# A change to a kernel

A Trainium2 kernel in raw Bass. Each change is traced through the code before it is run; then its result is given, and at the end why.

## The inputs

From the reference program:

~~~python
kernel_name = 'mk_recurrent_d2_jaxref_r4_09f4bf'
~~~

The reference program's inputs, by name, type and shape:

~~~text
L0_attn_x: float32 [4, 1024, 256]
L0_attn_h_filter: float32 [4, 256]
L0_attn_g_filter: float32 [4, 256]
L0_attn_h_synth: float32 [4, 256]
L0_attn_g_synth: float32 [4, 256]
L0_attn_norm_gamma: float32 [256]
L0_attn_norm_beta: float32 [256]
L0_ffn_w1_w: float32 [1024, 256]
L0_ffn_w1_s: float32 [1024]
L0_ffn_w2_w: float32 [1024, 256]
L0_ffn_w2_s: float32 [1024]
L0_ffn_h1_w: float32 [1024, 1024]
L0_ffn_h1_s: float32 [1024]
L0_ffn_h2_w: float32 [1024, 1024]
L0_ffn_h2_s: float32 [1024]
L0_ffn_w3_w: float32 [256, 1024]
L0_ffn_w3_s: float32 [256]
L1_attn_ln1_g: float32 [256]
L1_attn_ln1_b: float32 [256]
L1_attn_Wd: float32 [256, 256]
L1_attn_bd: float32 [256]
L1_attn_Wbc: float32 [32, 256]
L1_attn_bbc: float32 [32]
L1_attn_A_log: float32 [256, 16]
L1_attn_D: float32 [256]
L1_attn_ln2_g: float32 [256]
L1_attn_ln2_b: float32 [256]
L1_attn_W1: float32 [1024, 256]
L1_attn_b1: float32 [1024]
L1_attn_W2: float32 [256, 1024]
L1_attn_b2: float32 [256]
L1_ffn_norm_weight: float32 [256]
L1_ffn_gate_weight: bfloat16 [8, 256]
L1_ffn_gate_bias: bfloat16 [8]
L1_ffn_mlp1_weight: bfloat16 [8, 512, 256]
L1_ffn_mlp1_bias: bfloat16 [8, 512]
L1_ffn_mlp2_weight: bfloat16 [8, 256, 256]
L1_ffn_mlp2_bias: bfloat16 [8, 256]
~~~

## The kernel

This version passes the check below. Parts that the changes do not touch are left out, as marked.

~~~python
from contextlib import ExitStack
import concourse.bass as bass
from concourse import mybir
F32 = mybir.dt.float32
F32R = mybir.dt.float32r
F16 = mybir.dt.float16
BF16 = mybir.dt.bfloat16
ALU = mybir.AluOpType
ACT = mybir.ActivationFunctionType
AX_X = mybir.AxisListType.X
P = 128
B, L, D = 4, 1024, 256
KD = D // P
F = 1024
KF = F // P
N = 512
NC = L // N
NS = 16
# ... lines 19 to 27 left out
PACK = {}
# ... lines 29 to 40 left out
LB_STEPS = 3
# ... lines 42 to 48 stand in the diff
LAG = 2
# ... lines 50 to 60 stand in the diff
    @property
    def batch(self):
        return self.per * self.unit
# ... lines 64 to 66 left out
    def at(self, b, k):
        return (b + 1 + self.layer) * self.batch + k * self.unit
class Wave:
    def __init__(self, tag, place, at, y0, sqb, rsb, xr):
        half, quarter = N, N // 2
# ... lines 72 to 94 left out
def build(nc, a):
    ctx = ExitStack()
    with ctx:
# ... lines 98 to 109 left out
        gx = sb("gx", [P, KD, L], F32)
        x2 = sb("x2", [P, KD, L], F32)
# ... lines 112 to 133 left out
        eps = sb("eps", [P, 1], F32)
# ... lines 135 to 165 left out
        wave = Wave("", r1, 0, 43008, 33792, 18432, 38912)
# ... lines 167 to 177 left out
        rsm = r1("rsm", 45056, [P, N], F32)
        xrms = r1("xrms", 47104, [P, KD, N], F32)
        sq2 = r1("sq2", 40960, [P, KD, N], F32)
        rs3 = r1("rs3", 49152, [P, N], F32)
# ... lines 182 to 199 left out
        psy, psf = ps("psy"), ps("psf")
        psu = ctx.enter_context(nc.psum_tensor("psu", [P, 4, N], F32))
        psg, psb = psu[:, 0:2], psu[:, 2:4]
# ... lines 203 to 209 left out
        def chunk(t, c):
            return t[:, :, c * N:(c + 1) * N]
# ... lines 212 to 216 left out
        lf_bank = [psy[:, 0], psf[:, 0]]
# ... lines 218 to 225 left out
        signals_early, signals_late = [], []
        signals = signals_late
        layer = 0
        def sig(name, per, unit=1):
            s = Signal(ctx.enter_context(nc.semaphore(name)), layer, per, unit)
            signals.append(s)
            return s
        def one(name):
            return ctx.enter_context(nc.semaphore(name))
        packs_in = one("packs_in")
        w12_in = one("w12_in")
        h1_in = one("h1_in")
        h2_in = one("h2_in")
# ... lines 239 to 258 left out
        h_f = sig("h_f", NC * KF)
# ... lines 260 to 262 left out
        g1_f = sig("g1_f", NC * KF)
# ... lines 264 to 266 left out
        g2_f = sig("g2_f", NC * KF)
# ... lines 268 to 290 left out
        xr_in = sig("xr_in", NC, 16)
# ... lines 292 to 298 stand in the diff
        le_var = sig("le_var", NC)
# ... lines 300 to 322 left out
        lf_var = sig("lf_var", NC)
        lf_ln = sig("lf_ln", NC)
        lf_rstd = sig("lf_rstd", NC)
        lf_step = sig("lf_step", 2 * NC)
# ... lines 327 to 334 left out
        m_ms = sig("m_ms", NC)
        m_rms = sig("m_rms", NC)
        m_ln = sig("m_ln", NC)
# ... lines 338 to 347 left out
        Q = NC * NQ
        p1_mm = sig("p1_mm", Q)
        gmin_done = sig("gmin_done", Q)
        lin_done = sig("lin_done", Q)
        sg_done = sig("sg_done", Q)
        scaled = sig("scaled", Q)
        af_done = sig("af_done", Q)
# ... lines 355 to 359 left out
        moe_g = sig("moe_g", NC)
# ... lines 361 to 372 stand in the diff
        ends = [0]
# ... lines 374 to 382 stand in the diff
                      for task in range(3 * KF) for half in range(2)]
            return [(task, half) for at, task, half in starts if lo <= at < hi]
        @block.sync
        def _(sp):
            for s in signals_early + signals_late:
                sp.sem_inc(s.sem, s.start)
            def load_x(b, row):
                for c in range(NC):
                    sp.wait_ge(y_done.sem, y_done.at(b - 1, 1))
                    sp.dma_start(xn_chunk(c), a["x"][row][:, :, c * N:(c + 1) * N]).then_inc(x_in[c].sem, 16)
            def load_hidden(b):
                sp.wait_ge(head_done.sem, head_done.at(b, NC))
                sp.wait_ge(c_mm.sem, c_mm.at(b, NS))
                sp.dma_start(wf1[:], a["wf1"]).then_inc(wf1_in.sem, 16)
            def load_experts(b):
                sp.wait_ge(y_acc.sem, y_acc.at(b, NC * NS))
                sp.dma_start(mw1[:], a["mlp1_w"]).then_inc(mw_in.sem, 16)
                sp.dma_start(mw2[:], a["mlp2_w"]).then_inc(mw_in.sem, 16)
            def load_residual(b, row, w):
                for c in range(NC):
                    if w is wave:
                        sp.wait_ge(gate0.sem, gate0.at(b, NC))
                        sp.wait_ge(nf_done.sem, nf_done.at(b - 1, NC))
                    else:
# ... lines 407 to 416 stand in the diff
            sp.dma_start(gbias[:], a["gate_b"]).then_inc(packs_in, 16)
            load_x(0, 0)
            sp.wait_ge(h2_in, 16)
            sp.dma_start(wf2[:], a["wf2"]).then_inc(wl1_in, 16)
# ... lines 421 to 458 stand in the diff
            pool.dma_start(w2[:], a["w2"]).then_inc(w12_in, 16)
# ... lines 460 to 488 left out
            def ffn_task(b, c, task):
                kind, m = divmod(task, KF)
                k = c * KF + m
                if kind == 0:
                    pool.wait_ge(h_hi.sem, h_hi.at(b, k + 1))
                    pool.tensor_tensor(hp[:, 1, m], tf[:, m % 2], hp[:, 0, m], ALU.subtract)\
                        .then_inc(h_lo.sem, 1)
                elif kind == 2:
                    pool.wait_ge(g2_hi.sem, g2_hi.at(b, k + 1))
                    pool.tensor_tensor(g2p[:, m % 2, 1], tf[:, m % 2], g2p[:, m % 2, 0].bitcast(F32),
                                       ALU.subtract).then_inc(g2_lo.sem, 1)
# ... lines 500 to 544 left out
            def batch(b0, b1, last=False):
# ... lines 546 to 554 left out
                ahead = 0 if b0 is not None else b1
# ... lines 556 to 571 left out
                gated_out(b1, 1, ahead)
# ... lines 573 to 585 stand in the diff
            lo, hi = PACK["A_log"]
            act.activation(aneg[:], pk[:, lo:hi].rearrange("p (t n) -> p t n", t=KD), ACT.Exp)\
                .then_inc(act_const, 1)
            def split_input(b, c):
# ... lines 590 to 592 left out
                act.activation(xp[:, 0], xn_chunk(c), ACT.Copy).then_inc(li_hi.sem, 1)
# ... lines 594 to 606 left out
            def ffn_task(b, c, task):
                kind, m = divmod(task, KF)
# ... lines 609 to 653 left out
            def l0_gate(b, c):
                act.wait_ge(w3_mm.sem, w3_mm.at(b, (c + 1) * KF))
                act.wait_ge(y_acc.sem, y_acc.at(b - 1, (c + 1) * NS))
                for t in range(KD):
                    last = act.activation(gx[:, t, c * N:(c + 1) * N], psy[:, t], ACT.Silu,
                                          scale=col("w3_s", t))
                last.then_inc(gate0.sem, 1)
# ... lines 661 to 670 left out
            def lb_square(b, c, w):
                act.wait_ge(lb_cen.sem, lb_cen.at(b, c + 1))
                act.wait_ge(lb_var.sem, lb_var.at(b, c))
                act.activation(w.sqb[:], chunk(w.y0, c), ACT.Square).then_inc(lb_sq.sem, 1)
            def lb_root(b, c, w):
                act.wait_ge(lb_var.sem, lb_var.at(b, c + 1))
                act.wait_ge(lb_step.sem, lb_step.at(b, LB_STEPS * c))
# ... lines 678 to 687 stand in the diff
                    act.wait_ge(f2_mm.sem, f2_mm.at(b - 1, NC * KF))
# ... lines 689 to 691 left out
            def head_root(b, c):
# ... lines 693 to 697 left out
                act.activation(delta[c][:], delta[c][:], ACT.Exp, scale=-0.5).then_inc(le_rstd.sem, 1)
            def head_b16(b, c):
# ... lines 700 to 702 left out
            def softplus(b, c):
# ... lines 704 to 722 left out
            def lf_square(b, c, beside):
                act.wait_ge(lf_cen.sem, lf_cen.at(b, c + 1))
                if c == 0:
                    act.wait_ge(out_sent.sem, out_sent.at(b - 1, NC))
                    if beside:
                        act.wait_ge(h_f.sem, h_f.at(b + 1, NC * KF))
                else:
                    act.wait_ge(lf_var.sem, lf_var.at(b, c))
                act.activation(sq2[:], nrm[c][:], ACT.Square).then_inc(lf_sq.sem, 1)
            def lf_root(b, c):
                act.wait_ge(lf_var.sem, lf_var.at(b, c + 1))
                act.wait_ge(lf_step.sem, lf_step.at(b, 2 * c))
# ... lines 735 to 740 stand in the diff
# ... lines 741 to 745 left out
            def expert_square(b, c):
                if c == 0:
                    act.wait_ge(le_xb.sem, le_xb.at(b, NC))
                    act.wait_ge(lf_var.sem, lf_var.at(b, NC))
                else:
                    act.wait_ge(m_ms.sem, m_ms.at(b, c))
                act.activation(sqm[:], chunk(xb, c), ACT.Square).then_inc(m_sq.sem, 1)
            def expert_root(b, c):
                act.wait_ge(m_ms.sem, m_ms.at(b, c + 1))
                act.wait_ge(m_step.sem, m_step.at(b, c))
                act.activation(rsm[:], psg[:, 1], ACT.Ln, bias=eps[:]).then_inc(m_ln.sem, 1)
                act.wait_ge(m_ln.sem, m_ln.at(b, c + 1))
                act.activation(rsm[:], rsm[:], ACT.Exp, scale=-0.5).then_inc(m_rms.sem, 1)
# ... lines 759 to 765 left out
            def expert_high(b, r):
# ... lines 767 to 769 left out
                act.activation(ap2[r % NA][:, 0], gate[:, r % NG], ACT.Copy).then_inc(ahi_done.sem, 1)
            def expert_gate(b, c):
                act.wait_ge(moe_s.sem, moe_s.at(b, c + 1))
                if c >= 1:
                    act.wait_ge(out_m.sem, out_m.at(b, c))
                act.activation(gate1[:], sum16[:], ACT.Silu).then_inc(moe_g.sem, 1)
            def opening():
                for c in range(NC):
                    for n in range(NS):
                        if c == 0:
# ... lines 780 to 795 stand in the diff
# ... lines 796 to 799 left out
# ... lines 800 to 806 stand in the diff
            def batch(b0, b1, last=False):
                for c in range(NC):
# ... lines 809 to 811 left out
                    for n in range(NS):
# ... lines 813 to 819 left out
                        if b0 is not None and c == 0:
                            for at, piece in ((LI_SQ_AT, l0_square), (LI_VAR_AT, l0_std), (LI_SPLIT_AT, split_input)):
# ... lines 822 to 833 stand in the diff
                            if n == 7:
# ... lines 835 to 869 stand in the diff
# ... lines 870 to 872 left out
                        if b0 is not None:
                            for at, piece, c in ((2, lb_square, 0), (4, lb_root, 0), (8, lb_square, 1),
                                                 (10, lb_root, 1)):
# ... lines 876 to 882 stand in the diff
# ... lines 883 to 888 left out
                    expert_gate(b1, 1)
            act.wait_ge(dve_const, DVE_CONST)
            l0_square(0, 0)
# ... lines 892 to 904 stand in the diff
# ... lines 905 to 907 left out
            def l0_mean(b, c):
# ... lines 909 to 911 left out
                else:
                    pe.wait_ge(h_f.sem, h_f.at(b, c * KF))
# ... lines 914 to 917 left out
            def ffn_half(b, c, task, half):
                kind, m = divmod(task, KF)
                k = c * KF + m
                cols = slice(m * P, (m + 1) * P)
                if kind == 0:
                    bank = psf if m % 2 == 0 else psy
                    if half == 1:
                        pass
                    elif m == 0 and c == 0:
                        pe.wait_ge(scaled.sem, scaled.at(b - 2, Q))
# ... lines 928 to 933 stand in the diff
                    elif m == 1 and c == 0:
                        pe.wait_ge(lin_done.sem, lin_done.at(b - 2, Q))
                    elif m == 1:
                        pe.wait_ge(gate0.sem, gate0.at(b, c))
                    else:
                        pe.wait_ge(silu_a.sem, silu_a.at(b, k - 1))
                        pe.wait_ge(h_f.sem, h_f.at(b, k - 1))
# ... lines 941 to 949 left out
                if kind == 1:
# ... lines 951 to 973 stand in the diff
                pe.wait_ge(g2_lo.sem, g2_lo.at(b, k + 1))
                if k == 0:
                    pe.wait_ge(w3_in, 16)
                elif m == 0:
                    pe.wait_ge(lf_ln.sem, lf_ln.at(b - 1, 1))
                for t in range(KD):
                    for part in range(2):
                        last = pe.matmul(psy[:, t], w3[:, m, t * P:(t + 1) * P], g2p[:, m % 2, part],
                                         start=(m == 0 and part == 0), stop=(m == KF - 1 and part == 1))
                last.then_inc(w3_mm.sem, 1)
# ... lines 984 to 1063 left out
            def lf_average(b, c, beside):
                pe.wait_ge(y_acc.sem, y_acc.at(b, (c + 1) * NS))
                if c == 0:
                    pe.wait_ge(head_done.sem, head_done.at(b, NC))
                    if beside:
                        pe.wait_ge(h_f.sem, h_f.at(b + 1, NC * KF))
                elif beside:
                    pe.wait_ge(g2_f.sem, g2_f.at(b + 1, NC * KF))
                average(lf_bank[c], chunk(so, c)).then_inc(lf_mean.sem, 1)
# ... lines 1073 to 1164 left out
            def opening():
                for c in range(NC):
                    for n in range(NS):
# ... lines 1168 to 1170 left out
                                    piece(0, 1)
# ... lines 1172 to 1177 stand in the diff
                                piece(0, wave0)
                        if c == 1:
                            for at, piece, k in ((11, lb_average, 0), (12, lb_variance, 0), (13, lb_average, 1),
# ... lines 1181 to 1187 stand in the diff
                l0_var(1, 0)
            def batch(b0, b1, last=False):
                for c in range(NC):
                    for n in range(NS):
                        if b1 is not None:
                            spread_b(b1, c, n)
# ... lines 1194 to 1199 stand in the diff
                            for at, piece in ((LI_AT, l0_mean), (LI_VAR_AT, l0_var)):
# ... lines 1201 to 1207 left out
                        if b1 is not None and c == 1:
                            if n == 4:
                                lf_average(b1, 0, b0 is not None)
                            if n == 7:
                                lf_variance(b1, 0)
# ... lines 1213 to 1223 stand in the diff
                        if k == RMS_AT:
                            expert_mean(b1, 0)
                        if k == RMS1_AT:
# ... lines 1227 to 1234 left out
                        if k == TURN_AT:
                            expert_turn(b1, 0)
                        if k == TURN1_AT:
# ... lines 1238 to 1243 stand in the diff
                    expert_spread(b1, 0, ahead)
# ... lines 1245 to 1268 left out
            opening()
# ... lines 1270 to 1282 stand in the diff
            def const(ins):
# ... lines 1284 to 1300 left out
            for j, name in enumerate(("h_synth", "g_synth")):
                lo, hi = PACK[name]
# ... lines 1303 to 1346 left out
            def wavelets_and_attention(b, b1, w, beside=None):
# ... lines 1348 to 1370 left out
                def taps(name, t):
                    lo, _ = PACK[name]
# ... lines 1373 to 1385 left out
                half, quarter = L // 2, L // 4
                for buf, width in ((w.l1b, half), (w.h1b, half), (w.h2b, quarter), (w.low2, quarter), (w.low1, half)):
                    for side in (0, width + 1):
# ... lines 1389 to 1403 stand in the diff
                step(dve.tensor_reduce(w.zs[:], w.q0[:], AX_X, ALU.add))
                settle(0)
# ... lines 1406 to 1417 stand in the diff
                settle(0)
                step(dve.reciprocal(w.rden[:], w.rden[:]))
# ... lines 1420 to 1454 left out
            def lb_scale(b, c, w):
                dve.wait_ge(lb_rstd.sem, lb_rstd.at(b, c + 1))
                dve.tensor_tensor(chunk(w.y0, c), chunk(w.y0, c), both(w.rsb[:]), ALU.mult).then_inc(lb_step.sem, 1)
                dve.wait_ge(lb_step.sem, lb_step.at(b, LB_STEPS * c + 1))
                for t in range(KD):
                    part = w.y0[:, t, c * N:(c + 1) * N]
                    dve.tensor_scalar(part, part, col("gamma", t), col("beta", t), ALU.mult, ALU.add)\
                        .then_inc(lb_step.sem, 1)
            def head_center(b, c):
                dve.wait_ge(le_mean.sem, le_mean.at(b, c + 1))
                if c == 1:
                    dve.wait_ge(le_copy.sem, le_copy.at(b, c + 1))
                dve.tensor_tensor(xc[c], chunk(gx, c), both(hb[c]), ALU.subtract).then_inc(le_cen.sem, 1)
            def head_step(b, c, at, ins):
                ins.then_inc(le_step.sem, 1)
                dve.wait_ge(le_step.sem, le_step.at(b, LE_STEPS * c + at))
            def head_norm(b, c):
                dve.wait_ge(le_rstd.sem, le_rstd.at(b, c + 1))
                if c == 0:
                    dve.wait_ge(x2n.sem, x2n.at(b, NC))
# ... lines 1475 to 1495 left out
            def head_softplus(b, c):
                dve.wait_ge(z_ln.sem, z_ln.at(b, c + 1))
                head_step(b, c, 9, dve.scalar_tensor_tensor(delta[c][:], zt[:], 0.0, delta[c][:],
                                                            ALU.max, ALU.add))
            def head_late(b, c):
                dve.wait_ge(le_xb.sem, le_xb.at(b, c + 1))
                dve.wait_ge(le_copy.sem, le_copy.at(b, c + 1))
                for t in range(KD):
                    last = dve.scalar_tensor_tensor(gx[:, t, c * N:(c + 1) * N], xn1[c][:, t], col("D", t),
                                                    xc[c][:, t], ALU.mult, ALU.add)
                head_step(b, c, LE_STEPS, last)
                dve.tensor_tensor(chunk(so, c), delta[c][:], xn1[c], ALU.mult).then_inc(head_done.sem, 1)
# ... lines 1508 to 1532 left out
            def lf_center(b, c):
                dve.wait_ge(lf_mean.sem, lf_mean.at(b, c + 1))
                if c == 0:
                    dve.wait_ge(da_done.sem, da_done.at(b, NS))
                else:
                    dve.wait_ge(da_done.sem, da_done.at(b, NC * NS))
                dve.tensor_tensor(nrm[c][:], chunk(so, c), both(lf_bank[c]), ALU.subtract)\
                    .then_inc(lf_cen.sem, 1)
            def lf_scale(b, c):
                dve.wait_ge(lf_rstd.sem, lf_rstd.at(b, c + 1))
                dve.tensor_tensor(nrm[c][:], nrm[c][:], both(rs3[:]), ALU.mult).then_inc(lf_step.sem, 1)
                dve.wait_ge(lf_step.sem, lf_step.at(b, 2 * c + 1))
                for t in range(KD):
                    last = dve.tensor_scalar(nrm[c][:, t], nrm[c][:, t], col("ln2_g", t), col("ln2_b", t),
                                             ALU.mult, ALU.add)
                last.then_inc(lf_step.sem, 1)
            def block_out(b, c):
                dve.wait_ge(f2_mm.sem, f2_mm.at(b, (c + 1) * KF))
                for t in range(KD):
                    part = so[:, t, c * N:(c + 1) * N]
                    last = dve.scalar_tensor_tensor(part, psb[:, t], col("b2", t), part, ALU.add, ALU.add)
                last.then_inc(block_done.sem, 1)
            def expert_norm(b, c):
                dve.wait_ge(m_rms.sem, m_rms.at(b, c + 1))
                dve.wait_ge(nf_done.sem, nf_done.at(b, c))
                dve.tensor_tensor(xrms[:], chunk(xb, c), both(rsm[:]), ALU.mult).then_inc(m_step.sem, 1)
                dve.wait_ge(m_step.sem, m_step.at(b, c + 1))
# ... lines 1560 to 1572 stand in the diff
                for largest, chosen in ((gm1, first), (gm2, second)):
                    step(dve.tensor_reduce(largest[:], lg[:], AX_X, ALU.max))
                    step(dve.tensor_tensor(gtmp[:], lg[:], last8(largest[:]), ALU.is_equal))
                    step(dve.tensor_tensor(gtmp[:], gtmp[:], rank[:], ALU.mult))
                    step(dve.tensor_reduce(gix[:], gtmp[:], AX_X, ALU.max))
                    step(dve.tensor_tensor(chosen[:], gtmp[:], last8(gix[:]), ALU.is_equal))
# ... lines 1579 to 1584 stand in the diff
                step(dve.tensor_scalar(gw1[:], gw1[:], A_UP, None, ALU.mult))
                step(dve.tensor_tensor(gw2[:], gex[:], gw1[:], ALU.mult))
# ... lines 1587 to 1589 left out
                step(dve.tensor_scalar(comb[:, :, 0:E], comb[:, :, E:2 * E], 1.0 / ALPHA, None, ALU.mult))
                high, middle, low = (combs[:, :, part:part + 2 * E] for part in (0, 64, 96))
# ... lines 1592 to 1598 stand in the diff
                dve.wait_ge(cs_done.sem, cs_done.at(b, c))
                dve.tensor_copy(cs[:, c], psg[:, 1]).then_inc(cs_done.sem, 1)
            def expert_clip(b, r):
                e, t = divmod(r % NQ, KD)
                bank = psy if r % 2 == 0 else psg
                dve.wait_ge(p1_mm.sem, p1_mm.at(b, r + 1))
                if r >= NG:
                    dve.wait_ge(alo_done.sem, alo_done.at(b, r - NG + 1))
                dve.tensor_scalar(gate[:, r % NG], bank[:, 0], mbias[:, e, 0, t:t + 1], LIMIT,
                                  ALU.add, ALU.min).then_inc(gmin_done.sem, 1)
# ... lines 1609 to 1612 left out
            def expert_scale(b, r):
# ... lines 1614 to 1616 left out
                dve.scalar_tensor_tensor(lin[r % NL][:], lin[r % NL][:], lin_one[:, e, t:t + 1],
                                         psf[:, 0], ALU.add, ALU.mult).then_inc(scaled.sem, 1)
            def expert_sum(b, c):
# ... lines 1620 to 1622 left out
                dve.wait_ge(moe_r.sem, moe_r.at(b, c + 1))
# ... lines 1624 to 1632 stand in the diff
                def second_chunk(n):
# ... lines 1634 to 1647 left out
                l0_scale(1, 0)
# ... lines 1649 to 1655 stand in the diff
                            if task < KF:
                                ffn_task(b0, c, task)
# ... lines 1658 to 1678 left out
                                    piece(b1, 1)
# ... lines 1680 to 1694 stand in the diff
                if b1 is not None:
# ... lines 1696 to 1718 left out
                    expert_sum(b1, 1)
# ... lines 1720 to 1732 stand in the diff
# ... lines 1733 to 1782 left out
~~~

## The check

Each version is built for the chip and then run in the instruction-level simulator with its race detector on. The run must end, and the outputs must be finite and agree with the reference within bounds. A version can fail by a data race, a semaphore race, a deadlock, NaN or inf, wrong values, a read of memory that it has not written, or a refusal by the build. The simulator fills memory that was never written with NaN and refuses most reads of bytes that still belong to an earlier tile. The race detector takes semaphore waits and drains, with what follows from them, as order. Queue order serves between TensorE's matmuls and transposes, except in the row-tile case below; on another engine it does not order a compute instruction's write after an earlier compute instruction's read, whatever the distance. It also counts as data races, when nothing orders them, two engines on one PSUM bank and 32-partition quadrant, reads included; two matmuls from different row tiles of one tiling mode into one bank and quadrant; and two Pool instructions in which different Q7 cores both read or both write the same 16 partitions, the cores being counted from each operand's start partition. A wait on an engine's compute instruction covers its earlier compute instructions. Most reads of SBUF or PSUM bytes last written under another tensor's name are refused, padding included.

## Change 1, to the kernel above

~~~diff
--- before.py
+++ after.py
@@ -42,7 +42,7 @@
 LE_STEPS = 10
 HEAD_STEPS = 3
 LE_PARTS = HEAD_STEPS + 1
-GATE_STEPS = 24
+CHOICE_STEPS, GATE_STEPS = 13, 24
 NJ = L // P
 NQ = E * KD
 NG, NL, NA = 6, 4, 5
@@ -50,11 +50,12 @@
 LAG_DOWN = 5
 OUT_LAG = 6
 LATE_AT = NQ + OUT_LAG + 6
-GATE0_AT = 0
 NEXT_AT, NEXT_CENTER_AT, NEXT_SQ_AT, NEXT_VAR_AT, NEXT_STD_AT, NEXT_SCALE_AT, NEXT_SPLIT_AT, NEXT_LOW_AT = \
     26, 27, 28, 30, 31, 32, 33, 33
 LI_AT, LI_SQ_AT, LI_VAR_AT, LI_SCALE_AT, LI_SPLIT_AT, LI_LOW_AT = 4, 5, 6, 7, 8, 9
-LF_VAR_AT, RMS_AT, RMS1_AT, LOGITS_AT, ATTN_AT, NUM_AT, TURN_AT, TURN1_AT = 2, 3, 4, 6, 7, 8, 9, 11
+LF_MEAN_AT, LF_VAR_AT, RMS_AT, RMS1_AT, ATTN_AT, LOGITS_AT, NUM_AT, EXP_AT, TURN_AT, TURN1_AT = 1, 3, 4, 6, 7, 8, 9, 10, 11, 12
+PAIRED = (((0, 0), (0, 1), (0, 2), (0, 3)), ((1, 0), (1, 1), (1, 2), (1, 3)),
+          ((0, 4), (1, 4), (0, 5), (1, 5)), ((0, 6), (0, 7), (1, 6), (1, 7)))
 class Signal:
     def __init__(self, sem, layer, per, unit=1):
         self.sem, self.layer, self.per, self.unit = sem, layer, per, unit
@@ -292,7 +293,7 @@
         gy = sig("gy", NC)
         x2n = sig("x2n", NC)
         layer = 1
-        le_copy = sig("le_copy", NC)
+        le_copy = sig("le_copy", NC, 16)
         le_mean = sig("le_mean", NC)
         le_cen = sig("le_cen", NC)
         le_sq = sig("le_sq", NC)
@@ -361,12 +362,6 @@
         out_m = sig("out_m", NC)
         out_ready = sig("out_ready", NC)
         out_sent = sig("out_sent", NC, 16)
-        arrived = one("arrived")
-        released = {e: one(f"released_{e}") for e in ("pool", "act", "pe", "dve")}
-        def next_turn(engine, name):
-            engine.sem_inc(arrived, 1)
-            engine.wait_ge(released[name], 1)
-            engine.sem_inc(released[name], -1)
         block = ctx.enter_context(nc.Block())
         def xn_chunk(c):
             return xn[:, :, 1 + c * N:1 + (c + 1) * N]
@@ -374,9 +369,18 @@
         for products in (4 * KD, 2 * KF, 2 * KF + 2 * KD):
             for _ in range(KF):
                 ends.append(ends[-1] + products)
+        due = list(ends)
+        for task in (KF, KF + 1, 2 * KF, 2 * KF + 1):
+            due[task] += 12
         def tasks(step):
             lo, hi = (ends[-1] * s / NS for s in (step, step + 1))
-            return [task for task in range(3 * KF) if lo <= ends[task] < hi]
+            return [task for task in range(3 * KF) if lo <= due[task] < hi]
+        over = ends[1:]
+        over[KF], over[2 * KF] = due[KF + 1], due[2 * KF + 1]
+        last_high = ends[KF] * NS // ends[-1]
+        def ended(step):
+            lo, hi = (ends[-1] * s / NS for s in (step, step + 1))
+            return [task for task in range(2 * KF) if lo <= over[task] < hi]
         def halves(step, late):
             lo, hi = (ends[-1] * s / (2 * NS) for s in (2 * step + late, 2 * step + late + 1))
             starts = [(ends[task] + half * (2 * KD if task < KF else KF), task, half)
@@ -407,10 +411,16 @@
                         sp.wait_ge(y_done.sem, y_done.at(b, 1))
                     sp.wait_ge(x2n.sem, x2n.at(b, c))
                     sp.dma_start(w.xr[:], a["x"][row][:, :, c * N:(c + 1) * N]).then_inc(xr_in.sem, 16)
-            def store_out(b, row):
+            def copy_residual(b, c):
+                sp.wait_ge(x2n.sem, x2n.at(b, c + 1))
+                sp.wait_ge(out_ready.sem, out_ready.at(b - 1, c + 1))
+                sp.dma_start(chunk(x2, c), chunk(gx, c)).then_inc(le_copy.sem, 16)
+            def store_out(b, row, ahead):
                 for c in range(NC):
                     sp.wait_ge(out_ready.sem, out_ready.at(b, c + 1))
                     sp.dma_start(a["out"][row][:, :, c * N:(c + 1) * N], outc[:]).then_inc(out_sent.sem, 16)
+                    if ahead:
+                        copy_residual(b + 1, c)
             sp.dma_start(pk[:], a["pack"]).then_inc(packs_in, 16)
             sp.dma_start(mbias16[:], a["mlp1_b"]).then_inc(packs_in, 16)
             sp.dma_start(wgate[:], a["gate_w"]).then_inc(packs_in, 16)
@@ -421,38 +431,23 @@
             sp.dma_start(wd[:], a["wd"]).then_inc(wl1_in, 16)
             for half in range(2):
                 sp.dma_start(wbc[:, :, half * 64:half * 64 + 64], a["wbc"]).then_inc(wl1_in, 16)
-            def turn(row, last=False):
-                load_hidden(-1)
-                load_experts(-1)
-                load_residual(0, row, wave)
-                if not last:
-                    load_x(1, row + 1)
-                sp.wait_ge(p1_mm.sem, p1_mm.at(-1, 1))
-                sp.wait_ge(sg_done.sem, sg_done.at(-1, 1))
-                sp.wait_ge(gmin_done.sem, gmin_done.at(-1, 1))
-                sp.wait_ge(af_done.sem, af_done.at(-1, 1))
-                for s in signals_early:
-                    sp.sem_inc(s.sem, -s.batch)
-                store_out(-1, row - 1)
-            def take_down(group):
-                sp.wait_ge(arrived, len(released))
-                sp.sem_inc(arrived, -len(released))
-                for s in group:
-                    sp.sem_inc(s.sem, -s.batch)
-                for s in released.values():
-                    sp.sem_inc(s, 1)
+            def turn(row):
+                load_hidden(row - 1)
+                load_experts(row - 1)
+                load_residual(row, row, wave)
+                if row + 1 < B:
+                    load_x(row + 1, row + 1)
+                store_out(row - 1, row - 1, True)
             load_residual(0, 0, wave0)
+            copy_residual(0, 0)
             load_x(1, 1)
-            take_down(signals_early + signals_late)
-            with sp.Fori(0, B - 2) as i:
-                turn(i + 1)
-                take_down(signals_late)
-            turn(B - 1, last=True)
-            take_down(signals_late)
-            load_hidden(-1)
-            load_experts(-1)
-            store_out(-1, B - 1)
-            sp.wait_ge(out_sent.sem, out_sent.at(-1, NC))
+            copy_residual(0, 1)
+            for row in range(1, B):
+                turn(row)
+            load_hidden(B - 1)
+            load_experts(B - 1)
+            store_out(B - 1, B - 1, False)
+            sp.wait_ge(out_sent.sem, out_sent.at(B - 1, NC))
         @block.gpsimd
         def _(pool):
             pool.dma_start(w1[:], a["w1"]).then_inc(w12_in, 16)
@@ -573,13 +568,9 @@
                 expert_out(b1, 1)
             l0_low(0, 0)
             opening()
-            next_turn(pool, "pool")
-            with pool.Fori(0, B - 2):
-                batch(0, -1)
-                next_turn(pool, "pool")
-            batch(0, -1, last=True)
-            next_turn(pool, "pool")
-            batch(None, -1)
+            for row in range(1, B):
+                batch(row, row - 1, last=row == B - 1)
+            batch(None, B - 1)
         @block.scalar
         def _(act):
             act.wait_ge(packs_in, 16 * 4)
@@ -678,10 +669,6 @@
                 act.activation(w.rsb[:], lb_bank(w), ACT.Ln, bias=eps[:]).then_inc(lb_ln.sem, 1)
                 act.wait_ge(lb_ln.sem, lb_ln.at(b, c + 1))
                 act.activation(w.rsb[:], w.rsb[:], ACT.Exp, scale=-0.5).then_inc(lb_rstd.sem, 1)
-            def head_copy(b, c):
-                act.wait_ge(x2n.sem, x2n.at(b, c + 1))
-                act.wait_ge(out_ready.sem, out_ready.at(b - 1, c + 1))
-                act.activation(chunk(x2, c), chunk(gx, c), ACT.Copy).then_inc(le_copy.sem, 1)
             def head_square(b, c):
                 act.wait_ge(le_cen.sem, le_cen.at(b, c + 1))
                 if c == 0:
@@ -735,6 +722,16 @@
                 act.activation(rs3[:], lf_bank[c], ACT.Ln, bias=eps[:]).then_inc(lf_ln.sem, 1)
                 act.wait_ge(lf_ln.sem, lf_ln.at(b, c + 1))
                 act.activation(rs3[:], rs3[:], ACT.Exp, scale=-0.5).then_inc(lf_rstd.sem, 1)
+            def hidden_roots(b):
+                act.wait_ge(lf_var.sem, lf_var.at(b, NC))
+                act.wait_ge(lf_step.sem, lf_step.at(b, 2))
+                act.activation(rs3[:], lf_bank[1], ACT.Ln, bias=eps[:]).then_inc(lf_ln.sem, 1)
+                act.wait_ge(m_ms.sem, m_ms.at(b, 1))
+                act.activation(rsm[:], psg[:, 1], ACT.Ln, bias=eps[:]).then_inc(m_ln.sem, 1)
+                act.wait_ge(lf_ln.sem, lf_ln.at(b, NC))
+                act.activation(rs3[:], rs3[:], ACT.Exp, scale=-0.5).then_inc(lf_rstd.sem, 1)
+                act.wait_ge(m_ln.sem, m_ln.at(b, 1))
+                act.activation(rsm[:], rsm[:], ACT.Exp, scale=-0.5).then_inc(m_rms.sem, 1)
             def hidden1(b, c, m):
                 k = c * KF + m
                 act.wait_ge(f1_mm.sem, f1_mm.at(b, k + 1))
@@ -780,16 +777,16 @@
                             for at, piece in ((LI_SQ_AT, l0_square), (LI_VAR_AT, l0_std), (LI_SPLIT_AT, split_input)):
                                 if n == at:
                                     piece(0, 1)
-                        if c == 1 and n == GATE0_AT:
-                            l0_gate(0, 0)
                         for task in tasks(n):
-                            if task == KF:
-                                ffn_high(0, c, task - 1)
                             ffn_task(0, c, task)
+                            if (c, task) == (1, 0):
+                                l0_gate(0, 0)
                             if 1 <= task < KF:
                                 ffn_high(0, c, task - 1)
                             elif task >= KF:
                                 ffn_high(0, c, task)
+                        if n == last_high:
+                            ffn_high(0, c, KF - 1)
                         if c == 0 and n == NS - 1:
                             q_expo(0, wave0)
                         if c == 1:
@@ -800,7 +797,7 @@
                             if n == 0:
                                 turn_copy(0, wave0)
                 l0_gate(0, 1)
-                for piece in (head_square, head_root, softplus, head_copy, head_b16):
+                for piece in (head_square, head_root, softplus, head_b16):
                     piece(0, 0)
                 for piece in (l0_square, l0_std, split_input):
                     piece(1, 0)
@@ -822,12 +819,10 @@
                                 if n == at:
                                     piece(b0, 1)
                         if b1 is not None and c == 0:
-                            for at, piece in ((4, head_copy), (6, head_square), (7, head_root),
+                            for at, piece in ((6, head_square), (7, head_root),
                                               (9, head_b16), (12, softplus)):
                                 if n == at:
                                     piece(b1, 1)
-                        if b0 is not None and c == 1 and n == GATE0_AT:
-                            l0_gate(b0, 0)
                         if b1 is not None and c == 1:
                             if n == 6:
                                 lf_square(b1, 0, b0 is not None)
@@ -835,35 +830,36 @@
                                 lf_root(b1, 0)
                         if b0 is not None:
                             for task in tasks(n):
-                                if task == KF:
-                                    ffn_high(b0, c, task - 1)
                                 ffn_task(b0, c, task)
+                                if (c, task) == (1, 0):
+                                    l0_gate(b0, 0)
                                 if 1 <= task < KF:
                                     ffn_high(b0, c, task - 1)
                                 elif task >= KF:
                                     ffn_high(b0, c, task)
+                            if n == last_high:
+                                ffn_high(b0, c, KF - 1)
                         if b1 is not None and c == 0 and n == NS - 2:
                             decay(b1, NS)
                             decay(b1, NS + 1)
-                if b1 is not None:
-                    lf_square(b1, 1, b0 is not None)
                 if b0 is not None:
                     l0_gate(b0, 1)
                 for k in range(NC * KF):
                     if k == LF_VAR_AT:
-                        lf_root(b1, 1)
                         expert_square(b1, 0)
                     if k == RMS_AT:
-                        expert_root(b1, 0)
+                        hidden_roots(b1)
                         expert_square(b1, 1)
                     if k == RMS1_AT:
                         expert_root(b1, 1)
                     if b0 is not None and k == ATTN_AT:
                         q_expo(b0, wave)
                         turn_copy(b0, wave)
-                    if k == NUM_AT:
+                    if k == EXP_AT:
                         gate_exp(b1)
                     hidden1(b1, *divmod(k, KF))
+                    if k == LF_MEAN_AT:
+                        lf_square(b1, 1, b0 is not None)
                 if b1 is not None:
                     for r in range(Q + LAG):
                         if r < Q:
@@ -876,7 +872,7 @@
                                 if r == at:
                                     piece(b0, c, wave)
                             for at, piece in ((13, head_square), (16, head_root), (23, softplus),
-                                              (LATE_AT, head_copy), (LATE_AT, head_b16)):
+                                              (LATE_AT, head_b16)):
                                 if r == at:
                                     piece(b0, 0)
                         if b0 is not None and not last:
@@ -892,13 +888,9 @@
             l0_std(0, 0)
             split_input(0, 0)
             opening()
-            next_turn(act, "act")
-            with act.Fori(0, B - 2):
-                batch(0, -1)
-                next_turn(act, "act")
-            batch(0, -1, last=True)
-            next_turn(act, "act")
-            batch(None, -1)
+            for row in range(1, B):
+                batch(row, row - 1, last=row == B - 1)
+            batch(None, B - 1)
         @block.tensor
         def _(pe):
             def average(out, rhs):
@@ -928,6 +920,8 @@
                     if half == 1:
                         pass
                     elif m == 0:
+                        if c >= 1:
+                            pe.wait_ge(g2_f.sem, g2_f.at(b, c * KF))
                         pe.wait_ge(w12_in, 32)
                         pe.wait_ge(li_lo.sem, li_lo.at(b, c + 1))
                         pe.wait_ge(li_ln.sem, li_ln.at(b, c + 1))
@@ -951,23 +945,30 @@
                     src, w, mm, free, parts = hp, h1w, g1_mm, g1_f, (h_hi, h_lo)
                 else:
                     src, w, mm, free, parts = g1p, h2w, g2_mm, g2_f, (g1_hi, g1_lo)
-                if half == 1:
-                    pass
-                elif m >= 2:
+                if m < 2:
+                    before = h_f if kind == 1 else g1_f
+                    if (m, half) == (0, 0):
+                        pe.wait_ge(*((h1_in, 16) if kind == 1 else (h2_in, 16)))
+                        pe.wait_ge(before.sem, before.at(b, c * KF + KF - 1))
+                    elif (m, half) == (0, 1) and kind == 2:
+                        pe.wait_ge(before.sem, before.at(b, c * KF + KF))
+                    for out, t in PAIRED[2 * m + half]:
+                        for part in range(2):
+                            pe.wait_ge(parts[part].sem, parts[part].at(b, c * KF + t + 1))
+                            last = pe.matmul(psf[:, out], w[:, t, out * P:(out + 1) * P], src[:, part, t],
+                                             start=(t == 0 and part == 0), stop=(t == KF - 1 and part == 1))
+                        if t == KF - 1:
+                            last.then_inc(mm.sem, 1)
+                    return
+                if half == 0:
                     pe.wait_ge(free.sem, free.at(b, k - 1))
-                elif m == 0:
-                    pe.wait_ge(*((h1_in, 16) if kind == 1 else (h2_in, 16)))
-                    before = h_f if kind == 1 else g1_f
-                    pe.wait_ge(before.sem, before.at(b, c * KF + KF - 1))
                 for t in range(KF):
-                    if m == 0:
-                        pe.wait_ge(parts[half].sem, parts[half].at(b, c * KF + t + 1))
                     last = pe.matmul(psf[:, m % 2], w[:, t, cols], src[:, half, t],
                                      start=(t == 0 and half == 0), stop=(t == KF - 1 and half == 1))
                 if half == 1:
                     last.then_inc(mm.sem, 1)
-                    if kind == 2 and m >= 1:
-                        project(b, c, m - 1)
+                    if kind == 2:
+                        project(b, c, m - 2)
             def project(b, c, m):
                 k = c * KF + m
                 pe.wait_ge(g2_hi.sem, g2_hi.at(b, k + 1))
@@ -1172,6 +1173,9 @@
                         for late in range(2):
                             for task, half in halves(n, late):
                                 ffn_half(0, c, task, half)
+                                if (c, task, half) == (1, 0, 1):
+                                    project(0, 0, KF - 2)
+                                    project(0, 0, KF - 1)
                         for at, piece in (((0, NS - 1), attention_turn), ((1, 0), attention_kv),
                                           ((1, 1), attention_num)):
                             if (c, n) == at:
@@ -1181,7 +1185,8 @@
                                                  (13, lb_variance, 1)):
                                 if n == at:
                                     piece(0, k, wave0)
-                    project(0, c, KF - 1)
+                project(0, 1, KF - 2)
+                project(0, 1, KF - 1)
                 for piece in (head_mean, head_var, head_delta0, head_delta1, head_bc):
                     piece(0, 0)
                 l0_mean(1, 0)
@@ -1194,6 +1199,9 @@
                         if b0 is not None:
                             for task, half in halves(n, 0):
                                 ffn_half(b0, c, task, half)
+                                if (c, task, half) == (1, 0, 1):
+                                    project(b0, 0, KF - 2)
+                                    project(b0, 0, KF - 1)
                         if b1 is not None:
                             spread_c(b1, c, n)
                         if b0 is not None and c == 0:
@@ -1213,11 +1221,11 @@
                         if b0 is not None:
                             for task, half in halves(n, 1):
                                 ffn_half(b0, c, task, half)
-                    if b0 is not None:
-                        project(b0, c, KF - 1)
+                if b0 is not None:
+                    project(b0, 1, KF - 2)
+                    project(b0, 1, KF - 1)
                 ahead = 0 if b0 is not None else b1
                 if b1 is not None:
-                    lf_average(b1, 1, b0 is not None)
                     for k in range(NC * KF + 1):
                         if k == LF_VAR_AT:
                             lf_variance(b1, 1)
@@ -1238,6 +1246,8 @@
                             expert_turn(b1, 1)
                         if k < NC * KF:
                             hidden1(b1, *divmod(k, KF), b0 is not None)
+                        if k == LF_MEAN_AT:
+                            lf_average(b1, 1, b0 is not None)
                         if k >= 1:
                             hidden2(b1, *divmod(k - 1, KF))
                 if b1 is not None:
@@ -1270,13 +1280,9 @@
             pe.wait_ge(wl1_in, 64)
             pe.wait_ge(packs_in, 64)
             pe.wait_ge(b2_in, 48)
-            next_turn(pe, "pe")
-            with pe.Fori(0, B - 2):
-                batch(0, -1)
-                next_turn(pe, "pe")
-            batch(0, -1, last=True)
-            next_turn(pe, "pe")
-            batch(None, -1)
+            for row in range(1, B):
+                batch(row, row - 1, last=row == B - 1)
+            batch(None, B - 1)
         @block.vector
         def _(dve):
             k = 0
@@ -1389,15 +1395,16 @@
                         step(dve.memset(buf[:, :, side:side + 1], 0.0))
                 for t in range(KD):
                     analysis(xn, L, lambda t: w.l1b[:, t, 1:half + 1], lambda t: w.h1b[:, t, 1:half + 1], [t])
-                    if b1 is not None and t == 0:
-                        lf_scale(b1, 1)
                 if b1 is not None:
-                    expert_norm(b1, 0)
-                    expert_norm(b1, 1)
+                    lf_center(b1, 1)
                 settle(0)
                 analysis(w.l1b, half, lambda t: w.l2[:, t, :], lambda t: w.h2b[:, t, 1:quarter + 1])
                 settle(0)
                 dve.tensor_scalar(w.qe[:], w.l2[:], 0.0, None, ALU.min).then_inc(q_min.sem, 1)
+                if b1 is not None:
+                    lf_scale(b1, 1)
+                    expert_norm(b1, 0)
+                    expert_norm(b1, 1)
                 dve.wait_ge(q_exp.sem, q_exp.at(b, 1))
                 dve.scalar_tensor_tensor(w.q0[:], w.l2[:], 0.0, w.qe[:], ALU.max, ALU.add).then_inc(q_done.sem, 1)
                 dve.wait_ge(q_done.sem, q_done.at(b, 1))
@@ -1406,12 +1413,14 @@
                 for t in range(KD):
                     step(dve.tensor_scalar(w.zm[:, t], headmask[:], w.zs[:, t:t + 1], None, ALU.mult))
                 if b1 is not None:
-                    expert_gate(b1)
+                    expert_choice(b1)
                 dve.wait_ge(kv_mm.sem, kv_mm.at(b, 1))
                 settle(0)
                 dve.tensor_tensor(w.kvm[:], kv_bank(w)[:, 0:KD * P].rearrange("p (t n) -> p t n", t=KD),
                                   headmask[:].rearrange("p (o n) -> p o n", o=1).broadcast_to([P, KD, P]),
                                   ALU.mult).then_inc(kv_masked.sem, 1)
+                if b1 is not None:
+                    expert_weights(b1)
                 dve.wait_ge(num_mm.sem, num_mm.at(b, 1))
                 step(dve.tensor_scalar(w.rden[:], (psf if w is wave else psg)[:, 1].rearrange("p (t n) -> p t n", t=KD), ATTN_EPS,
                                        None, ALU.add))
@@ -1560,13 +1569,15 @@
                 for t in range(KD):
                     last = dve.tensor_scalar(nf[:, c, t], xrms[:, t], col("norm_w", t), None, ALU.mult)
                 last.then_inc(nf_done.sem, 1)
-            def expert_gate(b):
-                at = 0
+            def gate_steps(b, at):
                 def step(ins):
                     nonlocal at
                     at += 1
                     ins.then_inc(gate_step.sem, 1)
                     dve.wait_ge(gate_step.sem, gate_step.at(b, at))
+                return step
+            def expert_choice(b):
+                step = gate_steps(b, 0)
                 dve.wait_ge(gate_mm.sem, gate_mm.at(b, 1))
                 step(dve.tensor_copy(lg16[:], psg[:, 1, 0:NJ * E].rearrange("p (j e) -> p j e", e=E)))
                 step(dve.tensor_copy(lg[:], lg16[:]))
@@ -1579,6 +1590,8 @@
                     if chosen is first:
                         step(dve.scalar_tensor_tensor(lg[:], first[:], -3e38, lg[:], ALU.mult, ALU.add))
                 dve.tensor_tensor(gex[:], gm2[:], gm1[:], ALU.subtract).then_inc(gate_d.sem, 1)
+            def expert_weights(b):
+                step = gate_steps(b, CHOICE_STEPS)
                 dve.wait_ge(gate_e.sem, gate_e.at(b, 1))
                 step(dve.tensor_scalar(gw1[:], gex[:], 1.0, None, ALU.add))
                 step(dve.reciprocal(gw1[:], gw1[:]))
@@ -1592,7 +1605,6 @@
                 step(dve.tensor_copy(high, comb[:]))
                 step(dve.tensor_tensor(comb[:], comb[:], high, ALU.subtract))
                 step(dve.tensor_copy(middle, comb[:]))
-                assert at == GATE_STEPS
                 dve.tensor_tensor(low, comb[:], middle, ALU.subtract).then_inc(comb_done.sem, 1)
             def expert_parts(b, c):
                 dve.wait_ge(comb_t.sem, comb_t.at(b, c + 1))
@@ -1624,9 +1636,8 @@
                 dve.tensor_tensor(sum16[:], chunk(xb, c), sum16[:], ALU.add).then_inc(moe_s.sem, 1)
             def opening():
                 for n in range(NS):
-                    for task in tasks(n):
-                        if 1 <= task <= 2 * KF:
-                            ffn_task(0, 0, task - 1)
+                    for task in ended(n):
+                        ffn_task(0, 0, task)
                     for at, piece in ((LI_AT, l0_center), (LI_SCALE_AT, l0_scale)):
                         if n == at:
                             piece(0, 1)
@@ -1649,7 +1660,7 @@
             def batch(b0, b1, last=False):
                 for c in range(NC):
                     for n in range(NS):
-                        late = [t - 1 for t in tasks(n) if t >= 1] if b0 is not None else []
+                        late = ended(n) if b0 is not None else []
                         if b1 is not None:
                             state_input(b1, c, n)
                         for task in late[:1]:
@@ -1680,15 +1691,15 @@
                         for i, task in enumerate(late):
                             if i >= 2 or task >= KF:
                                 ffn_task(b0, c, task)
-                if b1 is not None:
-                    lf_center(b1, 1)
                 if b0 is not None:
                     wavelets_and_attention(b0, b1, wave)
                 else:
+                    lf_center(b1, 1)
                     lf_scale(b1, 1)
                     expert_norm(b1, 0)
                     expert_norm(b1, 1)
-                    expert_gate(b1)
+                    expert_choice(b1)
+                    expert_weights(b1)
                     block_out(b1, 0)
                     expert_parts(b1, 0)
                     expert_parts(b1, 1)
@@ -1720,13 +1731,9 @@
             l0_center(0, 0)
             l0_scale(0, 0)
             opening()
-            next_turn(dve, "dve")
-            with dve.Fori(0, B - 2):
-                batch(0, -1)
-                next_turn(dve, "dve")
-            batch(0, -1, last=True)
-            next_turn(dve, "dve")
-            batch(None, -1)
+            for row in range(1, B):
+                batch(row, row - 1, last=row == B - 1)
+            batch(None, B - 1)
 _NAMES = ("x", "pack", "w1", "w2", "h1", "h2", "w3", "wd", "wbc", "wf1", "wf2", "mlp1_w", "mlp1_b", "mlp2_w",
           "mlp2_b", "gate_w", "gate_b")
 def kernel(**inputs):
~~~

### Trace

**Step 1. Hunks in order.**
- Constants: `CHOICE_STEPS, GATE_STEPS = 13, 24`. `GATE0_AT` goes. The `LF_MEAN_AT`…`TURN1_AT` slots shift. `PAIRED` is new.
- `le_copy` becomes `sig("le_copy", NC, 16)`, a DMA semaphore.
- `arrived`, `released` and `next_turn` go.
- `due`, `over`, `last_high` and `ended` re-time the FFN tasks.
- SP: `copy_residual` copies gx to x2 by DMA. `turn` is unrolled and `take_down` goes.
- Pool, ACT, PE, DVE: plain loops over rows.
- ACT: `head_copy` is removed, `hidden_roots` is new, `lf_square(b1, 1)` moves after `hidden1` k=1, and `gate_exp` moves to k=10. `l0_gate(…, 0)` follows task (1,0).
- PE: paired halves in psf[:,0:2], `project` lags by 2, and `lf_average(b1, 1)` moves to k=1.
- DVE: `lf_center`, `lf_scale` and `expert_norm` move. The gate is split into `expert_choice` and `expert_weights`.

**Step 2. Task timing.** KF=8, KD=2. Products are 8, 16 and 20 per task, so ends[8]=64, ends[16]=192, ends[24]=352, and a step spans 22. The shifted values are due[8]=76, due[9]=92, due[16]=204 and due[17]=224. ends[10]=96 and ends[18]=232, so task order holds. `last_high` = 64·16//352 = 2, and task 7 (56) also falls in step 2, before the trailing `ffn_high(…, KF - 1)`. ACT task 8 is in step 3. `over[7]`=64, `over[8]`=92, `over[9]`=96 and `over[15]`=192, so tasks 0..15 each appear once on DVE.

**Step 3. Paired matmuls.** For out 0, t runs 0..3 (call 0), then 4,5 (call 2), then 6,7 (call 3). Out 1 runs 0..3 (call 1), then 4,5, then 6,7. Each starts at t=0 part 0, stops at t=7 part 1, and increments mm once. The two groups use different banks, so neither start clears the other's bits. For kind 1 both psf banks must be free: m=6 used psf and m=7 used psy, so `before.at(b, c*KF + KF - 1)` covers it. For kind 2, out 1 waits on `g1_f` KF at (0,1). For kind 0, c=1, the new `g2_f.at(b, c * KF)` guards psf. All closed.

**Step 4. Could `project` lag deadlock on g2p's two slots?** At m=2 half 1, g2_mm is incremented and then project(0) runs, freeing slot 0 for ACT m=2. At m=7 project(5) runs, freeing the slot for ACT m=7. Chunk 0's last two run after (1,0,1), behind the psf wait of (1,0,0), which needs ACT's m=7, and that is available. `l0_gate` sits after ACT's task 0, which needs both halves of PE's task 0, not the last two projects. No cycle.

**Step 5. Hidden phase order.** PE `lf_average(1)` runs after hidden1 k=1. DVE `lf_center` follows, then ACT `lf_square` after its hidden1 k=1. lf_variance is at k=3. ACT `expert_square` at 3 waits `lf_var` NC. `hidden_roots` at 4 waits m_ms(1), which PE supplies with `expert_mean` at 4. DVE then runs lf_scale and both norms, the second using expert_root at 6. DVE puts q_min before `lf_scale`, and ACT's q_expo is at 7. Logits come at 8, then expert_choice, kv_masked, num at 9, gate_exp at 10 and expert_weights. No wait points backward.

**Step 6. Step count and overlaps.** expert_choice has 2 copies, 5+5 in the loop and 1 mask: 13, equal to CHOICE_STEPS. xrms (47104..51200) covers rs3 (49152). lf_scale waits `lf_step` 2c+1 after reading rs3 and before xrms is written. rsm (45056..47104) is disjoint from sq2 (40960..45056) and from rs3.

**Step 7. Removed barriers.** All `at` targets grow with b, (b+1+layer)·batch, so no reset is needed. Largest printed: le_copy at(3,2)=(3+1+1)·32+32=192. Whether every cross-batch hazard has its own wait depends on lines left out.

**Step 8. le_copy as a DMA semaphore.** Its batch is 32. For b=0 the base is at(0,0)=(0+1+1)·32=64, with targets 80 and 96. Removed with `head_copy` was ACT's in-order issue of increments. Now:
`sp.dma_start(chunk(x2, c), chunk(gx, c)).then_inc(le_copy.sem, 16)`.
Question: can copy(0,1) be in flight with copy(0,0)? SP issues copy(0,0), then load_x(1,1), then copy(0,1). The waits between are `y_done.at(0, 1)`, `x2n.at(0, 2)` and `out_ready.at(-1, 2)`, the last met by the start value. None of these printed waits concerns le_copy. x2n(0,2) needs the second residual load, issued before copy(0,0), so it says nothing about that copy's end.

**Step 9. Who waits for the intermediate value?** `head_late(b, 0)` waits `le_copy.at(b, 1)`, which is 80, then writes gx chunk 0, the bytes copy(0,0) reads. head_norm for c=0 waits `x2n.at(b, NC)`, so copy(0,1) may already be issued by then. The other wait, in `head_center` c=1, is for 96; if it preceded, the hazard would close. Its call site is left out. However, ACT does all chunk 0 head pieces in the opening and `head_square` for chunk 1 only at n=6 of the next batch, which points to head_late(0,0) coming first.

**Step 10. Can other increments meet 80?** The Trainium skill's DMA page states that completion is not FIFO per issuing engine and that two DMAs in flight on one semaphore can satisfy a wait before the first has landed. So copy(0,1)'s 16, or a mix, can meet the wait for 80. Elsewhere this kernel keeps chunk loads on separate `x_in[c]` semaphores. xr_in is serialised by `x2n.at(b, c)`. le_copy has neither.

**Step 11. Steady turns.** In `store_out`, copy(b+1,0) is followed by `out_ready.at(b, 2)`. Whether that wait also orders the two copies depends on lines left out.

**Step 12. Weighing.** Task order, banks and step counts close on printed lines. The open fault is the le_copy wait of 16 above base, which either of two unordered DMAs can meet in the opening. The consequent gx write-after-read follows from it. The forecast is a semaphore race. The doubts are head_late's unseen position and whether the detector orders increments of one SP queue.

Verdict before the run: it fails with a semaphore race (chance of passing: 36 in 100).

### Result

The version failed with a semaphore race.

~~~text
SemaphoreRace: DVE (I-11711) waits for semaphore $158 le_copy >= 80, which can be met by SP (I-268) (incremented it to 80) and also by SP (I-275) (incremented it to 96): on hardware the wait may pass after either.
~~~

## Trying a fix

Step 10 found this fault: I-268 is copy(0,0), I-275 is copy(0,1), and `head_late(0, 0)` matches DVE I-11711, waiting for 80. A wait on `le_copy.at(b, c)` in `copy_residual` serialises both places of issue without changing the semaphore's name or counts for left-out readers.

~~~diff
--- before.py
+++ after.py
@@ -413,4 +413,5 @@
                     sp.dma_start(w.xr[:], a["x"][row][:, :, c * N:(c + 1) * N]).then_inc(xr_in.sem, 16)
             def copy_residual(b, c):
+                sp.wait_ge(le_copy.sem, le_copy.at(b, c))
                 sp.wait_ge(x2n.sem, x2n.at(b, c + 1))
                 sp.wait_ge(out_ready.sem, out_ready.at(b - 1, c + 1))
~~~

SP now waits for 64 before copy(0,0), which the start value meets, and for 80 before copy(0,1). The increment to 96 thus follows the increments counted by DVE's wait. Later batches follow the same arithmetic. The new wait needs only an earlier DMA, so it closes no cycle. The main risk is a hidden race among the moved pieces, or an order that `head_copy` gave ACT and left-out lines used. Chance of passing: 66 in 100.

The patched version passed the check.

The run confirms that one wait in `copy_residual` closes the race and that nothing else failed the check; the patched version was not run on a chip. The patch cures the fault: copy(0,1) is issued only after copy(0,0) has completed. It gives up the overlap of the two copies and holds back whatever SP issues next. That the wait for 80 is `head_late(0, 0)` fits the printed lines, though its call site is left out.

## Why change 1 failed

The deciding rule, that completion is not FIFO per issuing engine and that two DMAs in flight on one semaphore can fill each other's count, comes from the Trainium skill's DMA page. Before the change one ACT instruction per chunk raised the count, in ACT's order. A chip could be harmed: `head_late` could overwrite `gx` chunk 0 while one of the DMA engines that share the copy to `x2` still reads it (not run).

The trace in hindsight. The forecast was right. Step 10 decided it, on the arithmetic of step 8, and both hold. The result settles both doubts left in step 12: the detector does not order increments of one SP queue here, and no wait for 96 protects the wait for 80. Step 9's place for `head_late(0, 0)` was inferred from ACT's order, since its call site is left out. Step 8's "met by the start value" rests on the unprinted `start`. Step 4's reading of ACT's task 0, and step 5's "No wait points backward", also lean on left-out lines. The patched version passed, so step 7's open question about the removed barriers brought no further failure in this check.

To carry over. When copies move from a compute engine to DMA queues, check every wait for an intermediate count: unless the second DMA is issued only after the first has completed, each needs its own semaphore or the wait has to be for the total of both, whatever the issue order.
